# A change to a kernel

A Trainium2 kernel in raw Bass. Each change is traced through the code before it is run; then its result is given, and at the end why.

## The inputs

From the reference program:

~~~python
kernel_name = 'mk_dlrm_tower_d1_rec_r8_40f16d'
~~~

The reference program's inputs, by name, type and shape:

~~~text
r_dense_output: float32 [512, 128]
ids: int32 [512, 26]
tbl_0: float32 [1000, 128]
tbl_1: float32 [12500, 128]
tbl_2: float32 [1250, 128]
tbl_3: float32 [1000, 128]
tbl_4: float32 [125000, 128]
tbl_5: float32 [1250, 128]
tbl_6: float32 [12500, 128]
tbl_7: float32 [1000, 128]
tbl_8: float32 [1000, 128]
tbl_9: float32 [1250, 128]
tbl_10: float32 [1250, 128]
tbl_11: float32 [12500, 128]
tbl_12: float32 [1250, 128]
tbl_13: float32 [1000, 128]
tbl_14: float32 [12500, 128]
tbl_15: float32 [1250, 128]
tbl_16: float32 [1250, 128]
tbl_17: float32 [1000, 128]
tbl_18: float32 [12500, 128]
tbl_19: float32 [1000, 128]
tbl_20: float32 [1250, 128]
tbl_21: float32 [1250, 128]
tbl_22: float32 [12500, 128]
tbl_23: float32 [1250, 128]
tbl_24: float32 [12500, 128]
tbl_25: float32 [12500, 128]
W_top1: float32 [607, 512]
b_top1: float32 [512]
W_top2: float32 [512, 256]
b_top2: float32 [256]
W_top3: float32 [256, 1]
~~~

## The kernel

This version passes the check below.

~~~python
from contextlib import ExitStack
import concourse.bass as bass
from concourse import mybir
F32 = mybir.dt.float32
F32R = mybir.dt.float32r
BF16 = mybir.dt.bfloat16
I32 = mybir.dt.int32
ALU = mybir.AluOpType
ACT = mybir.ActivationFunctionType
P = 128
D = 128
BATCH = 512
TILES = BATCH // P
ROWS = [1000, 12500, 1250, 1000, 125000, 1250, 12500, 1000, 1000, 1250, 1250, 12500, 1250, 1000, 12500, 1250, 1250,
        1000, 12500, 1000, 1250, 1250, 12500, 1250, 12500, 12500]
TABLES = len(ROWS)
SLOTS = 32
USED = TABLES + 1
H1, H2 = 512, 256
HOT_FROM = [(0, 0), (3, 0), (7, 0), (8, 0), (13, 0), (17, 0), (19, 0), (2, 0)]
ONEHOT = [f for f, _ in HOT_FROM]
FROM = [t * P for _, t in HOT_FROM]
NHOT = len(ONEHOT)
FULL = FROM.count(0)
ORDER = ONEHOT + [f for f in range(TABLES) if f not in ONEHOT]
HOT_IN = [sum(first <= t for _, first in HOT_FROM) for t in range(TILES)]
TP = 125
DEPTH = [ROWS[f] // TP for f in ONEHOT]
DEPTHS = (8, 10)
MAXDEPTH = max(DEPTHS)
PARTS = [[(0, d // 2), (d // 2, d)] if j == 0 else [(0, d)] for j, d in enumerate(DEPTH)]
PARTS_BEFORE = [sum(len(p) for p in PARTS[:j]) for j in range(NHOT + 1)]
BY_SCALAR = [2 if j % 3 == 1 else 1 for j in range(NHOT)]
SCALAR_BEFORE = [sum(BY_SCALAR[:j]) for j in range(NHOT + 1)]
HOT_BEFORE = [sum(DEPTH[:j]) - SCALAR_BEFORE[j] for j in range(NHOT + 1)]
SLOT_FEATURE = [0] + [1 + f for f in ORDER]
QUAD = 4
ROW_UNITS = [[range(q, min(q + QUAD, TABLES)) for q in range(HOT_IN[t], TABLES, QUAD)] for t in range(TILES)]
GROUPS = P // QUAD
CHUNK = 8
CHUNKS = GROUPS // CHUNK
PITCH = 128
GCOLS = USED - 1
GROWS = (QUAD - 1) * SLOTS + USED
PAIRS = USED * (USED - 1) // 2
KT = 3
KP = PAIRS // KT
GRAM_BANK_TILE = TILES - 2
WARM_UP = 11
RAW_RING, SPLIT_RING, IDS_RING, HOT_RING, X_RING = 3, 2, 3, 6, 4
HOT_S_RING = SPLIT_RING * max(BY_SCALAR)
def packed_blocks():
    half, b = 14, 7
    blocks = [((g0, 1, ng), (f0, 0, nf)) for g0, ng, f0, nf in
              [(half, USED - half, 0, half), (b, b, 0, b), (3 * b, USED - 3 * b, half, b)]]
    for r in range(1, b):
        m = sum(1 for i in range(4) if i * b + r < USED)
        blocks.append(((r, b, m), (0, b, r)))
    return blocks
def packed_pairs():
    return [(g0 + i * gs, f0 + i * fs + j)
            for (g0, gs, ng), (f0, fs, nf) in packed_blocks() for i in range(ng) for j in range(nf)]
def schedule():
    rows = [[("rows", t, u) for u in range(len(ROW_UNITS[t]))] for t in range(TILES)]
    gram = [[("gram", t, c) for c in range(CHUNKS)] for t in range(TILES)]
    early = rows[0] + rows[1]
    steps = [("hot", 0, 0)]
    for j in range(1, FULL):
        steps += [("hot", j, 0)] + early[j - 1:j] * (j < FULL - 2)
    steps += early[FULL - 3:FULL]
    late = [("hot", j, 0) for j in range(FULL, NHOT)]
    for step in (late, gram[0][0:2], early[FULL:FULL + 1], gram[0][2:3], early[FULL + 1:], gram[0][3:4], "turn 0",
                 gram[1], "pairs 0", "turn 1", "l1 0", "pairs 1", "l2 0", rows[2][:-1], "l3 0", rows[2][-1:], "l1 1",
                 gram[2], "turn 2", "l2 1", rows[3][:3], "pairs 2", rows[3][3:], "l3 1",
                 gram[3], "turn 3", "l1 2", "pairs 3", "l1 3", "l2 2", "l2 3", "l3 2", "l3 3"):
        if isinstance(step, str):
            kind, t = step.split()
            step = [(kind, int(t), 0)]
        steps += step
    return steps
STEPS = schedule()
X_UNITS = [s for s in STEPS if s[0] in ("hot", "rows", "pairs")]
X_INDEX = {s: n for n, s in enumerate(X_UNITS)}
def banks():
    at, n = [], 0
    for kind, _, _ in STEPS:
        if kind == "gram":
            n = 0
        elif kind in ("hot", "rows", "pairs"):
            at.append(n % X_RING)
            n += 1
    return at
X_BANK = banks()
BY_VECTOR = [s[0] == "pairs" or (s[0] == "rows" and n > X_INDEX[("hot", NHOT - 1, 0)] + 1 and s[2] % 2 == 1)
             for n, s in enumerate(X_UNITS)]
def copies(n, by_vector):
    return BY_VECTOR[:n].count(by_vector)
def in_gram_bank(before):
    chunks = [n for n, s in enumerate(s for s in STEPS if s[0] == "gram") if s in STEPS[:before] and n % 2 == 0]
    return chunks[-1] + 1 if chunks else 0
def units_for(t, c):
    before = STEPS[:STEPS.index(("gram", t, c))]
    return 1 + max([n for n, s in enumerate(X_UNITS) if s in before and
                    (c == 0 and (s[0] == "hot" and FROM[s[1]] <= t * P or s[:2] == ("rows", t)) or c % 2 == 0 and X_BANK[n] >= 2)] or [-1])
def build(nc, gather_ids, hot_ids, consts, tables, dense_t, w_dense, w_dense2, w_pairs, b1, w2, b2, w3, out):
    with ExitStack() as ctx:
        def sb(name, shape, dt=F32):
            return ctx.enter_context(nc.sbuf_tensor(name, shape, dt))
        def psum(name, shape, dt=F32):
            return ctx.enter_context(nc.psum_tensor(name, shape, dt))
        def sem(name):
            return ctx.enter_context(nc.semaphore(name))
        idx = sb("idx", [P, TILES, TABLES], I32)
        ident_s = sb("ident", [P, P])
        ident = ident_s[:]
        numbers = sb("numbers", [TP, 4 * MAXDEPTH])
        row_number, minus_row_number = [
            {d: numbers[:, (i + s) * MAXDEPTH:(i + s + 1) * MAXDEPTH] for i, d in enumerate(DEPTHS)} for s in (0, 2)]
        rows = sb("rows", [P, TILES, TABLES - HOT_IN[0], D])
        raw = sb("raw", [TP, RAW_RING, MAXDEPTH, D])
        hi = sb("hi", [TP, SPLIT_RING, MAXDEPTH, D], F32R)
        lo = sb("lo", [TP, SPLIT_RING, MAXDEPTH, D], F32R)
        ids_b = sb("ids_b", [TP, IDS_RING, BATCH], I32)
        hot = sb("hot", [TP, HOT_RING, BATCH], F32R)
        hot_s = sb("hot_s", [TP, HOT_S_RING, BATCH], F32R)
        distance = sb("distance", [TP, BATCH])
        zeros = sb("zeros", [P, BATCH // 2])
        dense = sb("dense", [P, BATCH])
        x_t = sb("x_t", [P, BATCH, SLOTS])
        prod = sb("prod", [P, 2, GCOLS, GROUPS])
        PW = 4 * 7 * (SLOTS + 1)
        prod_b = sb("prod_b", [P, PW])
        packed = sb("packed", [P, 2, PAIRS])
        z_t = sb("z_t", [P, 2, KT, P])
        wd = sb("wd", [P, H1])
        wd2 = sb("wd2", [P, H1])
        wds = sb("wds", [P, H1])
        wp = sb("wp", [P, KT, H1])
        w2s = sb("w2s", [P, H1 // P, H2])
        w3s = sb("w3s", [P, H2 // P])
        b2s = sb("b2s", [P, H2 // P])
        h1 = sb("h1", [P, 2, H1])
        h2 = sb("h2", [P, 2, H2])
        y = sb("y", [1, BATCH])
        ps_g = [psum(f"ps_g{i}", [P, CHUNK, PITCH]) for i in range(2)]
        ps_x = [psum(f"ps_x{i}", [P, BATCH])[:] for i in range(2)]
        ps_x += [ps_g[0][:, i * (CHUNK // 2):(i + 1) * (CHUNK // 2), :].rearrange("p c n -> p (c n)") for i in range(2)]
        ps_l23 = psum("ps_l23", [P, 512])
        ps_l1 = psum("ps_l1", [P, H1])
        ps_l23 = [ps_x[2] if t == GRAM_BANK_TILE else ps_l23[:] for t in range(TILES)]
        idx_in = sem("idx_in")
        numbers_in = sem("numbers_in")
        ident_in = sem("ident_in")
        raw_in = [[sem(f"raw_in{r}_{i}") for i in range(max(len(p) for p in PARTS[r::RAW_RING]))] for r in range(RAW_RING)]
        ids_in = [sem(f"ids_in{i}") for i in range(IDS_RING)]
        dense_in = sem("dense_in")
        wd_in = sem("wd_in")
        wp_in = sem("wp_in")
        w2_in = sem("w2_in")
        rows_in = [[sem(f"rows_in{t}_{u}") for u in range(len(ROW_UNITS[t]))] for t in range(TILES)]
        pad_set = sem("pad_set")
        dense_set = sem("dense_set")
        ones_set = sem("ones_set")
        prod_set = sem("prod_set")
        wd_summed = sem("wd_summed")
        hi_ready = sem("hi_ready")
        lo_ready = sem("lo_ready")
        hot_ready = sem("hot_ready")
        hot_used = sem("hot_used")
        hot_s_ready = sem("hot_s_ready")
        distance_ready = sem("distance_ready")
        zeros_set = sem("zeros_set")
        x_ready = sem("x_ready")
        x_copied = {False: sem("x_copied_by_scalar"), True: sem("x_copied_by_vector")}
        gram_ready = sem("gram_ready")
        gram_copied = sem("gram_copied")
        turned = sem("turned")
        pairs_packed = sem("pairs_packed")
        l1_ready = sem("l1_ready")
        h1_ready = sem("h1_ready")
        l2_ready = sem("l2_ready")
        h2_ready = sem("h2_ready")
        l3_ready = sem("l3_ready")
        y_ready = sem("y_ready")
        out_done = sem("out_done")
        def x_places(unit):
            kind, a, u = unit
            bank = ps_x[X_BANK[X_INDEX[unit]]]
            if kind == "hot":
                return x_t[:, FROM[a]:, 1 + a], bank[:, FROM[a]:]
            g = ROW_UNITS[a][u]
            return (x_t[:, a * P:(a + 1) * P, 1 + g[0]:1 + g[-1] + 1],
                    bank[:, 0:len(g) * P].rearrange("d (s b) -> d b s", b=P))
        NBLOCKS = len(packed_blocks())
        block = ctx.enter_context(nc.Block())
        @block.sync
        def _(sp):
            sp.dma_start(idx[:], gather_ids).then_inc(idx_in, 16)
            def load_table(j):
                if j >= RAW_RING:
                    sp.wait_ge(lo_ready, PARTS_BEFORE[j - RAW_RING + 1])
                for i, (a, b) in enumerate(PARTS[j]):
                    sp.dma_start(raw[:, j % RAW_RING, a:b, :],
                                 tables[ONEHOT[j]].rearrange("(p k) d -> p k d", p=TP)[:, a:b, :]
                                 ).then_inc(raw_in[j % RAW_RING][i], 16)
            def load_ids(j):
                if j >= IDS_RING:
                    sp.wait_ge(hot_ready, HOT_BEFORE[j - IDS_RING + 1])
                    sp.wait_ge(hot_s_ready, SCALAR_BEFORE[j - IDS_RING + 1])
                sp.dma_start(ids_b[:, j % IDS_RING, :],
                             hot_ids[j:j + 1, :].to_broadcast([TP, BATCH])).then_inc(ids_in[j % IDS_RING], 16)
            load_ids(0)
            sp.dma_start(numbers[:], consts[0:TP, P:]).then_inc(numbers_in, 16)
            load_table(0)
            for j in range(1, NHOT):
                load_table(j)
                load_ids(j)
                if j == 1:
                    sp.dma_start(ident_s[:], consts[:, 0:P]).then_inc(ident_in, 16)
                    sp.dma_start(dense[:], dense_t).then_inc(dense_in, 16)
                if j == NHOT - 1:
                    sp.dma_start(wd[:], w_dense).then_inc(wd_in, 16)
                    sp.dma_start(wd2[:], w_dense2).then_inc(wd_in, 16)
                    sp.dma_start(wp[0:KP, :, :], w_pairs.rearrange("(k p) n -> p k n", p=KP)).then_inc(wp_in, 16)
                    sp.dma_start(wp[KP:KP + 1, KT - 1, :], b1).then_inc(wp_in, 16)
                    sp.dma_start(w2s[:], w2.rearrange("(k p) n -> p k n", p=P)).then_inc(w2_in, 16)
                    sp.dma_start(w3s[:], w3).then_inc(w2_in, 16)
                    sp.dma_start(b2s[:], b2).then_inc(w2_in, 16)
            sp.wait_ge(y_ready, TILES)
            sp.dma_start(out, y[:]).then_inc(out_done, 16)
            sp.wait_ge(out_done, 16)
        @block.gpsimd
        def _(pool):
            pool.wait_ge(idx_in, 16)
            for t in range(TILES):
                for u, unit in enumerate(ROW_UNITS[t]):
                    for g in unit:
                        pool.indirect_dma_start(rows[:, t, g - HOT_IN[0], :], None, tables[ORDER[g]],
                                                bass.IndirectOffsetOnAxis(idx[:, t, g:g + 1], 0)
                                                ).then_inc(rows_in[t][u], 16)
        @block.tensor
        def _(pe):
            def x_bank(unit):
                n = X_INDEX[unit]
                chunks = in_gram_bank(STEPS.index(unit))
                if X_BANK[n] >= 2 and chunks:
                    pe.wait_ge(gram_copied, QUAD * chunks)
                if X_BANK[n] in X_BANK[:n]:
                    m = max(m for m in range(n) if X_BANK[m] == X_BANK[n])
                    pe.wait_ge(x_copied[BY_VECTOR[m]], copies(m + 1, BY_VECTOR[m]))
                return ps_x[X_BANK[n]]
            def hot_rows(j):
                bank = x_bank(("hot", j, 0))
                for k in range(DEPTH[j]):
                    for i, (a, b) in enumerate(PARTS[j]):
                        if k == a:
                            pe.wait_ge(hi_ready, PARTS_BEFORE[j] + i + 1)
                            pe.wait_ge(lo_ready, PARTS_BEFORE[j] + i + 1)
                    n, ks = HOT_BEFORE[j] + k, k - (DEPTH[j] - BY_SCALAR[j])
                    if ks < 0:
                        pe.wait_ge(hot_ready, n + 1)
                        one_hot = hot[:, n % HOT_RING, :]
                    else:
                        pe.wait_ge(hot_s_ready, SCALAR_BEFORE[j] + ks + 1)
                        one_hot = hot_s[:, (SCALAR_BEFORE[j] + ks) % HOT_S_RING, :]
                    pe.matmul(bank[:, FROM[j]:], hi[:, j % SPLIT_RING, k, :], one_hot[:, FROM[j]:],
                              start=(k == 0), stop=False)
                    last = pe.matmul(bank[:, FROM[j]:], lo[:, j % SPLIT_RING, k, :], one_hot[:, FROM[j]:],
                                     start=False, stop=(k == DEPTH[j] - 1))
                    if ks < 0:
                        last.then_inc(hot_used, 1)
                last.then_inc(x_ready, 1)
            def gathered_rows(t, u):
                bank = x_bank(("rows", t, u))
                pe.wait_ge(ident_in, 16)
                pe.wait_ge(rows_in[t][u], 16 * len(ROW_UNITS[t][u]))
                for i, g in enumerate(ROW_UNITS[t][u]):
                    last = pe.transpose(bank[:, i * P:(i + 1) * P], rows[:, t, g - HOT_IN[0], :], ident)
                last.then_inc(x_ready, 1)
            def gram(t, c):
                units = units_for(t, c)
                for by_vector in (False, True):
                    if copies(units, by_vector):
                        pe.wait_ge(x_copied[by_vector], copies(units, by_vector))
                if t == 0 and c == 0:
                    pe.wait_ge(pad_set, 1)
                    pe.wait_ge(dense_set, 1)
                x = x_t[:, t * P:(t + 1) * P, :].rearrange("d (i q) s -> d i q s", q=QUAD)
                n = t * CHUNKS + c
                if n >= 2:
                    pe.wait_ge(gram_copied, QUAD * (n - 1))
                for i in range(CHUNK):
                    last = pe.matmul(ps_g[n % 2][0:GROWS, i, 0:QUAD * GCOLS],
                                     x[:, c * CHUNK + i, :, :].rearrange("d q s -> d (q s)")[:, 0:GROWS],
                                     x[:, c * CHUNK + i, :, 1:USED], start=True, stop=True)
                last.then_inc(gram_ready, 1)
            def turn_pairs(t):
                bank = x_bank(("pairs", t, 0))
                pe.wait_ge(pairs_packed, NBLOCKS * (t + 1))
                for k in range(KT):
                    last = pe.transpose(bank[0:KP, k * P:(k + 1) * P], packed[:, t % 2, k * KP:(k + 1) * KP], ident)
                last.then_inc(x_ready, 1)
            def layer1(t):
                if t == 0:
                    pe.wait_ge(wd_summed, 1)
                    pe.wait_ge(wp_in, 32)
                    pe.wait_ge(ones_set, 1)
                if t >= 1:
                    pe.wait_ge(h1_ready, t)
                for k in range(-1, KT):
                    if k == 0:
                        pe.wait_ge(x_copied[True], copies(X_INDEX[("pairs", t, 0)] + 1, True))
                    for n in range(H1 // P):
                        o, cols = ps_l1[:, n * P:(n + 1) * P], slice(n * P, (n + 1) * P)
                        if k < 0:
                            pe.matmul(o, wds[:, cols], dense[:, t * P:(t + 1) * P], start=(n == 0), stop=False,
                                      skip_group_check=True)
                        else:
                            kp = KP + (k == KT - 1)
                            last = pe.matmul(o, wp[0:kp, k, cols], z_t[0:kp, t % 2, k, :], start=False,
                                             stop=(k == KT - 1), skip_group_check=True)
                last.then_inc(l1_ready, 1)
            def layer2(t):
                if t == 0:
                    pe.wait_ge(w2_in, 48)
                elif t == GRAM_BANK_TILE:
                    pe.wait_ge(gram_copied, QUAD * (CHUNKS * TILES - 1))
                else:
                    pe.wait_ge(y_ready, t - 1 if t - 1 == GRAM_BANK_TILE else t)
                pe.wait_ge(h1_ready, t + 1)
                for n in range(H2 // P):
                    for k in range(H1 // P):
                        last = pe.matmul(ps_l23[t][:, n * P:(n + 1) * P], w2s[:, k, n * P:(n + 1) * P],
                                         h1[:, t % 2, k * P:(k + 1) * P], start=(k == 0), stop=(k == H1 // P - 1))
                last.then_inc(l2_ready, 1)
            def layer3(t):
                pe.wait_ge(h2_ready, (H2 // P) * (t + 1))
                for k in range(H2 // P):
                    last = pe.matmul(ps_l23[t][0:1, 384:384 + P], w3s[:, k:k + 1], h2[:, t % 2, k * P:(k + 1) * P],
                                     start=(k == 0), stop=(k == H2 // P - 1))
                last.then_inc(l3_ready, 1)
            pe.wait_ge(zeros_set, 1)
            for _ in range(WARM_UP):
                pe.matmul(ps_l1[:], zeros[:].bitcast(BF16)[:, 0:P], zeros[:].bitcast(BF16), start=True, stop=True)
            for kind, a, u in STEPS:
                if kind == "hot":
                    hot_rows(a)
                elif kind == "rows":
                    gathered_rows(a, u)
                elif kind == "gram":
                    gram(a, u)
                elif kind != "turn":
                    {"pairs": turn_pairs, "l1": layer1, "l2": layer2, "l3": layer3}[kind](a)
        @block.scalar
        def _(act):
            def high_part(j):
                if j >= SPLIT_RING:
                    act.wait_ge(x_ready, X_INDEX[("hot", j - SPLIT_RING, 0)] + 1)
                for i, (a, b) in enumerate(PARTS[j]):
                    act.wait_ge(raw_in[j % RAW_RING][i], 16 * len([m for m in range(j % RAW_RING, j + 1, RAW_RING)
                                                                     if i < len(PARTS[m])]))
                    act.activation(hi[:, j % SPLIT_RING, a:b, :], raw[:, j % RAW_RING, a:b, :],
                                   ACT.Copy).then_inc(hi_ready, 1)
            def one_hot(j):
                act.wait_ge(ids_in[j % IDS_RING], 16 * (j // IDS_RING + 1))
                if j == 0:
                    act.wait_ge(numbers_in, 16)
                for ks in range(BY_SCALAR[j]):
                    k = DEPTH[j] - BY_SCALAR[j] + ks
                    n = SCALAR_BEFORE[j] + ks
                    if n >= 1:
                        act.wait_ge(hot_s_ready, n)
                    act.activation(distance[:, FROM[j]:], ids_b[:, j % IDS_RING, FROM[j]:], ACT.Abs,
                                   bias=minus_row_number[DEPTH[j]][:, k:k + 1]).then_inc(distance_ready, 1)
                    act.wait_ge(distance_ready, n + 1)
                    act.activation(hot_s[:, n % HOT_S_RING, FROM[j]:], distance[:, FROM[j]:], ACT.Relu, bias=1.0,
                                   scale=-2.0).then_inc(hot_s_ready, 1)
            def copy_x(unit):
                n = X_INDEX[unit]
                if BY_VECTOR[n]:
                    return
                act.wait_ge(x_ready, n + 1)
                to, bank = x_places(unit)
                act.activation(to, bank, ACT.Copy).then_inc(x_copied[False], 1)
            def copy_gram(t, c):
                if t >= 2 and c == 0:
                    act.wait_ge(turned, t - 1)
                n = t * CHUNKS + c
                if n == 0:
                    act.wait_ge(prod_set, 1)
                act.wait_ge(gram_ready, n + 1)
                for q in range(QUAD):
                    p = slice(q * SLOTS, min((q + 1) * SLOTS, GROWS))
                    act.activation(prod[p, t % 2, :, c * CHUNK:(c + 1) * CHUNK].rearrange("p g i -> p i g"),
                                   ps_g[n % 2][p, :, q * GCOLS:(q + 1) * GCOLS], ACT.Copy).then_inc(gram_copied, 1)
            def relu1(t):
                act.wait_ge(l1_ready, t + 1)
                if t >= 2:
                    act.wait_ge(l2_ready, t - 1)
                act.activation(h1[:, t % 2, :], ps_l1[:], ACT.Relu).then_inc(h1_ready, 1)
            def relu2(t):
                act.wait_ge(l2_ready, t + 1)
                if t == 0:
                    act.wait_ge(w2_in, 48)
                if t >= 2:
                    act.wait_ge(l3_ready, t - 1)
                for n in range(H2 // P):
                    act.activation(h2[:, t % 2, n * P:(n + 1) * P], ps_l23[t][:, n * P:(n + 1) * P], ACT.Relu,
                                   bias=b2s[:, n:n + 1]).then_inc(h2_ready, 1)
            high_part(0)
            one_hot(0)
            high_part(1)
            one_hot(1)
            for step in STEPS:
                kind, a, u = step
                if kind in ("hot", "rows"):
                    copy_x(step)
                    if kind == "hot" and a + 2 < NHOT:
                        high_part(a + 2)
                        one_hot(a + 2)
                elif kind == "gram":
                    copy_gram(a, u)
                elif kind == "l1":
                    relu1(a)
                elif kind == "l2":
                    relu2(a)
        @block.vector
        def _(dve):
            def low_part(j, i):
                a, b = PARTS[j][i]
                dve.wait_ge(hi_ready, PARTS_BEFORE[j] + i + 1)
                dve.tensor_tensor(lo[:, j % SPLIT_RING, a:b, :], raw[:, j % RAW_RING, a:b, :],
                                  hi[:, j % SPLIT_RING, a:b, :].bitcast(F32), ALU.subtract).then_inc(lo_ready, 1)
            def one_hot(j, a, b):
                dve.wait_ge(ids_in[j % IDS_RING], 16 * (j // IDS_RING + 1))
                for k in range(a, b):
                    n = HOT_BEFORE[j] + k
                    if n >= HOT_RING:
                        dve.wait_ge(hot_used, n - HOT_RING + 1)
                    dve.tensor_scalar(hot[:, n % HOT_RING, FROM[j]:], ids_b[:, j % IDS_RING, FROM[j]:],
                                      row_number[DEPTH[j]][:, k:k + 1], None,
                                      ALU.is_equal).then_inc(hot_ready, 1)
            def turn_gram(t):
                dve.wait_ge(gram_copied, QUAD * CHUNKS * (t + 1))
                if t >= 1:
                    dve.wait_ge(pairs_packed, NBLOCKS * t)
                dve.transpose(prod_b[:, 0:GCOLS * SLOTS], prod[:, t % 2, :, :].rearrange("p g i -> p (g i)")
                              ).then_inc(turned, 1)
                dve.wait_ge(turned, t + 1)
                if t >= 2:
                    dve.wait_ge(x_ready, X_INDEX[("pairs", t - 2, 0)] + 1)
                at = 0
                for (g0, gs, ng), (f0, fs, nf) in packed_blocks():
                    step = gs * SLOTS + fs
                    first = (g0 - 1) * SLOTS + f0
                    base = first // step * step if step > SLOTS else first - first % SLOTS
                    v = prod_b[:, base:base + ng * step].rearrange("p (m s) -> p m s", s=step)
                    o = packed[:, t % 2, at:at + ng * nf].rearrange("p (m s) -> p m s", s=nf)
                    dve.tensor_copy(o, v[:, :, first - base:first - base + nf]).then_inc(pairs_packed, 1)
                    at += ng * nf
            def copy_z(t):
                n = X_INDEX[("pairs", t, 0)]
                dve.wait_ge(x_ready, n + 1)
                if t == 0:
                    dve.wait_ge(ones_set, 1)
                if t >= 2:
                    dve.wait_ge(l1_ready, t - 1)
                dve.tensor_copy(z_t[0:KP, t % 2, :, :],
                                ps_x[X_BANK[n]][0:KP, 0:KT * P].rearrange("p (k b) -> p k b", b=P)
                                ).then_inc(x_copied[True], 1)
            def copy_y(t):
                dve.wait_ge(l3_ready, t + 1)
                dve.tensor_copy(y[:, t * P:(t + 1) * P], ps_l23[t][0:1, 384:384 + P]).then_inc(y_ready, 1)
            def copy_x(unit):
                n = X_INDEX[unit]
                if not BY_VECTOR[n]:
                    return
                dve.wait_ge(x_ready, n + 1)
                to, bank = x_places(unit)
                dve.tensor_copy(to, bank).then_inc(x_copied[True], 1)
            dve.memset(zeros[:], 0.0).then_inc(zeros_set, 1)
            dve.memset(x_t[:, :, USED:SLOTS], 0.0).then_inc(pad_set, 1)
            dve.wait_ge(numbers_in, 16)
            one_hot(0, 0, 3)
            low_part(0, 0)
            one_hot(0, 3, 4)
            low_part(0, 1)
            one_hot(0, 4, DEPTH[0] - BY_SCALAR[0])
            for j in range(1, NHOT):
                low_part(j, 0)
                one_hot(j, 0, DEPTH[j] - BY_SCALAR[j])
            dve.wait_ge(dense_in, 16)
            dve.tensor_copy(x_t[:, :, 0].rearrange("d (t i q) -> d t i q", t=TILES, q=QUAD),
                            dense[:].rearrange("d (t q i) -> d t i q", t=TILES, q=QUAD)).then_inc(dense_set, 1)
            dve.memset(prod[96:P, :, :, :], 0.0).then_inc(prod_set, 1)
            dve.memset(z_t[96:P, :, KT - 1, :], 1.0).then_inc(ones_set, 1)
            dve.wait_ge(wd_in, 32)
            dve.tensor_tensor(wds[:], wd[:], wd2[:], ALU.add).then_inc(wd_summed, 1)
            for step in STEPS:
                kind, a, _ = step
                if kind in ("hot", "rows"):
                    copy_x(step)
                elif kind == "turn":
                    turn_gram(a)
                elif kind == "pairs":
                    copy_z(a)
                elif kind == "l3":
                    copy_y(a)
def kernel(**inputs):
    import numpy as np
    import concourse.bacc as bacc
    from concourse import mybir as mb
    from concourse.bass_utils import run_bass_kernel_spmd as run
    nc = bacc.Bacc("TRN2", target_bir_lowering=False, num_devices=1)
    ids = np.ascontiguousarray(inputs["ids"])
    w1 = np.ascontiguousarray(inputs["W_top1"])
    number = {}
    for f in range(USED):
        for g in range(f + 1, USED):
            number[f, g] = D + len(number)
    order = [number[tuple(sorted((SLOT_FEATURE[g], SLOT_FEATURE[f])))] for g, f in packed_pairs()]
    consts = np.zeros((P, P + 4 * MAXDEPTH), np.float32)
    consts[:, 0:P] = np.eye(P, dtype=np.float32)
    for i, depth in enumerate(DEPTHS):
        for p in range(TP):
            for k in range(depth):
                consts[p, P + i * MAXDEPTH + k] = p * depth + k
                consts[p, P + (i + 2) * MAXDEPTH + k] = -(p * depth + k)
    placed = ids.reshape(TILES, QUAD, GROUPS, TABLES).transpose(0, 2, 1, 3).reshape(BATCH, TABLES)
    data = {
        "gather_ids": placed[:, ORDER].reshape(TILES, P, TABLES).transpose(1, 0, 2),
        "hot_ids": placed[:, ONEHOT].T,
        "consts": consts,
        "dense_t": np.asarray(inputs["r_dense_output"]).T,
        "w_dense": w1[0:D],
        "w_dense2": w1[D + PAIRS:],
        "w_pairs": w1[order],
        "b1": np.asarray(inputs["b_top1"]).reshape(1, H1),
        "w2": inputs["W_top2"],
        "b2": np.asarray(inputs["b_top2"]).reshape(H2 // P, P).T,
        "w3": np.asarray(inputs["W_top3"]).reshape(H2 // P, P).T,
    }
    for f in range(TABLES):
        data[f"tbl_{f}"] = inputs[f"tbl_{f}"]
    arrays, ap = {}, {}
    for name, a in data.items():
        a = np.ascontiguousarray(a)
        arrays[f"in_{name}"] = a
        ap[name] = nc.dram_tensor(f"in_{name}", a.shape, mb.dt.from_np(a.dtype), kind="ExternalInput").ap()
    o = nc.dram_tensor("out_0", (1, BATCH), mb.dt.float32, kind="ExternalOutput").ap()
    build(nc, ap["gather_ids"], ap["hot_ids"], ap["consts"], [ap[f"tbl_{f}"] for f in range(TABLES)], ap["dense_t"],
          ap["w_dense"], ap["w_dense2"], ap["w_pairs"], ap["b1"], ap["w2"], ap["b2"], ap["w3"], o)
    r = run(nc, [arrays], core_ids=[0])
    return r.results[0]["out_0"].reshape(BATCH, 1)
~~~

## The check

Each version is built for the chip and then run in the instruction-level simulator with its race detector on. The run must end, and the outputs must be finite and agree with the reference within bounds. A version can fail by a data race, a semaphore race, a deadlock, NaN or inf, wrong values, a read of memory that it has not written, or a refusal by the build. The simulator fills memory that was never written with NaN and refuses most reads of bytes that still belong to an earlier tile. The race detector takes semaphore waits and drains, with what follows from them, as order. Queue order serves between TensorE's matmuls and transposes, except in the row-tile case below; on another engine it does not order a compute instruction's write after an earlier compute instruction's read, whatever the distance. It also counts as data races, when nothing orders them, two engines on one PSUM bank and 32-partition quadrant, reads included; two matmuls from different row tiles of one tiling mode into one bank and quadrant; and two Pool instructions in which different Q7 cores both read or both write the same 16 partitions, the cores being counted from each operand's start partition. A wait on an engine's compute instruction covers its earlier compute instructions. Most reads of SBUF or PSUM bytes last written under another tensor's name are refused, padding included.

## Change 1, to the kernel above

~~~diff
--- before.py
+++ after.py
@@ -17,7 +17,7 @@
 SLOTS = 32
 USED = TABLES + 1
 H1, H2 = 512, 256
-HOT_FROM = [(0, 0), (3, 0), (7, 0), (8, 0), (13, 0), (17, 0), (19, 0), (2, 0)]
+HOT_FROM = [(0, 0), (3, 0), (7, 0), (8, 0), (13, 0), (17, 0), (19, 0), (2, 0), (5, 3)]
 ONEHOT = [f for f, _ in HOT_FROM]
 FROM = [t * P for _, t in HOT_FROM]
 NHOT = len(ONEHOT)
@@ -36,6 +36,7 @@
 SLOT_FEATURE = [0] + [1 + f for f in ORDER]
 QUAD = 4
 ROW_UNITS = [[range(q, min(q + QUAD, TABLES)) for q in range(HOT_IN[t], TABLES, QUAD)] for t in range(TILES)]
+LAST_BY_VECTOR = 2
 GROUPS = P // QUAD
 CHUNK = 8
 CHUNKS = GROUPS // CHUNK
@@ -71,8 +72,8 @@
     late = [("hot", j, 0) for j in range(FULL, NHOT)]
     for step in (late, gram[0][0:2], early[FULL:FULL + 1], gram[0][2:3], early[FULL + 1:], gram[0][3:4], "turn 0",
                  gram[1], "pairs 0", "turn 1", "l1 0", "pairs 1", "l2 0", rows[2][:-1], "l3 0", rows[2][-1:], "l1 1",
-                 gram[2], "turn 2", "l2 1", rows[3][:3], "pairs 2", rows[3][3:], "l3 1",
-                 gram[3], "turn 3", "l1 2", "pairs 3", "l1 3", "l2 2", "l2 3", "l3 2", "l3 3"):
+                 gram[2], "turn 2", "l2 1", rows[3][:3], "pairs 2", rows[3][3:],
+                 gram[3], "turn 3", "l1 2", "pairs 3", "l3 1", "l1 3", "l2 2", "l2 3", "l3 2", "l3 3"):
         if isinstance(step, str):
             kind, t = step.split()
             step = [(kind, int(t), 0)]
@@ -82,19 +83,21 @@
 X_UNITS = [s for s in STEPS if s[0] in ("hot", "rows", "pairs")]
 X_INDEX = {s: n for n, s in enumerate(X_UNITS)}
 def banks():
-    at, n = [], 0
-    for kind, _, _ in STEPS:
+    at, run = [], 0
+    for kind, _, _ in STEPS + [("gram", TILES, 0)]:
         if kind == "gram":
-            n = 0
+            at += [(n - run + 2) % X_RING for n in range(run)]
+            run = 0
         elif kind in ("hot", "rows", "pairs"):
-            at.append(n % X_RING)
-            n += 1
+            run += 1
     return at
 X_BANK = banks()
 BY_VECTOR = [s[0] == "pairs" or (s[0] == "rows" and n > X_INDEX[("hot", NHOT - 1, 0)] + 1 and s[2] % 2 == 1)
              for n, s in enumerate(X_UNITS)]
 def copies(n, by_vector):
     return BY_VECTOR[:n].count(by_vector)
+def copied_by(chunks, by_vector):
+    return chunks // CHUNKS * LAST_BY_VECTOR if by_vector else chunks * QUAD - chunks // CHUNKS * LAST_BY_VECTOR
 def in_gram_bank(before):
     chunks = [n for n, s in enumerate(s for s in STEPS if s[0] == "gram") if s in STEPS[:before] and n % 2 == 0]
     return chunks[-1] + 1 if chunks else 0
@@ -148,6 +151,7 @@
         ps_l23 = psum("ps_l23", [P, 512])
         ps_l1 = psum("ps_l1", [P, H1])
         ps_l23 = [ps_x[2] if t == GRAM_BANK_TILE else ps_l23[:] for t in range(TILES)]
+        ps_l2 = [[ps_x[3] if t == TILES - 1 and n else ps_l23[t] for n in range(H2 // P)] for t in range(TILES)]
         idx_in = sem("idx_in")
         numbers_in = sem("numbers_in")
         ident_in = sem("ident_in")
@@ -173,7 +177,7 @@
         x_ready = sem("x_ready")
         x_copied = {False: sem("x_copied_by_scalar"), True: sem("x_copied_by_vector")}
         gram_ready = sem("gram_ready")
-        gram_copied = sem("gram_copied")
+        gram_copied = {False: sem("gram_copied_by_scalar"), True: sem("gram_copied_by_vector")}
         turned = sem("turned")
         pairs_packed = sem("pairs_packed")
         l1_ready = sem("l1_ready")
@@ -191,6 +195,11 @@
             g = ROW_UNITS[a][u]
             return (x_t[:, a * P:(a + 1) * P, 1 + g[0]:1 + g[-1] + 1],
                     bank[:, 0:len(g) * P].rearrange("d (s b) -> d b s", b=P))
+        def gram_places(n, q):
+            t, c = divmod(n, CHUNKS)
+            p = slice(q * SLOTS, min((q + 1) * SLOTS, GROWS))
+            return (prod[p, t % 2, :, c * CHUNK:(c + 1) * CHUNK].rearrange("p g i -> p i g"),
+                    ps_g[n % 2][p, :, q * GCOLS:(q + 1) * GCOLS])
         NBLOCKS = len(packed_blocks())
         block = ctx.enter_context(nc.Block())
         @block.sync
@@ -244,7 +253,7 @@
                 n = X_INDEX[unit]
                 chunks = in_gram_bank(STEPS.index(unit))
                 if X_BANK[n] >= 2 and chunks:
-                    pe.wait_ge(gram_copied, QUAD * chunks)
+                    pe.wait_ge(gram_copied[False], copied_by(chunks, False))
                 if X_BANK[n] in X_BANK[:n]:
                     m = max(m for m in range(n) if X_BANK[m] == X_BANK[n])
                     pe.wait_ge(x_copied[BY_VECTOR[m]], copies(m + 1, BY_VECTOR[m]))
@@ -288,7 +297,9 @@
                 x = x_t[:, t * P:(t + 1) * P, :].rearrange("d (i q) s -> d i q s", q=QUAD)
                 n = t * CHUNKS + c
                 if n >= 2:
-                    pe.wait_ge(gram_copied, QUAD * (n - 1))
+                    pe.wait_ge(gram_copied[False], copied_by(n - 1, False))
+                    if n % CHUNKS == 1:
+                        pe.wait_ge(gram_copied[True], copied_by(n - 1, True))
                 for i in range(CHUNK):
                     last = pe.matmul(ps_g[n % 2][0:GROWS, i, 0:QUAD * GCOLS],
                                      x[:, c * CHUNK + i, :, :].rearrange("d q s -> d (q s)")[:, 0:GROWS],
@@ -324,18 +335,18 @@
                 if t == 0:
                     pe.wait_ge(w2_in, 48)
                 elif t == GRAM_BANK_TILE:
-                    pe.wait_ge(gram_copied, QUAD * (CHUNKS * TILES - 1))
+                    pe.wait_ge(gram_copied[False], copied_by(CHUNKS * TILES - 1, False))
                 else:
                     pe.wait_ge(y_ready, t - 1 if t - 1 == GRAM_BANK_TILE else t)
                 pe.wait_ge(h1_ready, t + 1)
                 for n in range(H2 // P):
                     for k in range(H1 // P):
-                        last = pe.matmul(ps_l23[t][:, n * P:(n + 1) * P], w2s[:, k, n * P:(n + 1) * P],
+                        last = pe.matmul(ps_l2[t][n][:, n * P:(n + 1) * P], w2s[:, k, n * P:(n + 1) * P],
                                          h1[:, t % 2, k * P:(k + 1) * P], start=(k == 0), stop=(k == H1 // P - 1))
-                last.then_inc(l2_ready, 1)
+                    last.then_inc(l2_ready, 1)
             def layer3(t):
-                pe.wait_ge(h2_ready, (H2 // P) * (t + 1))
                 for k in range(H2 // P):
+                    pe.wait_ge(h2_ready, (H2 // P) * t + (k + 1 if t == TILES - 1 else H2 // P))
                     last = pe.matmul(ps_l23[t][0:1, 384:384 + P], w3s[:, k:k + 1], h2[:, t % 2, k * P:(k + 1) * P],
                                      start=(k == 0), stop=(k == H2 // P - 1))
                 last.then_inc(l3_ready, 1)
@@ -389,23 +400,22 @@
                 if n == 0:
                     act.wait_ge(prod_set, 1)
                 act.wait_ge(gram_ready, n + 1)
-                for q in range(QUAD):
-                    p = slice(q * SLOTS, min((q + 1) * SLOTS, GROWS))
-                    act.activation(prod[p, t % 2, :, c * CHUNK:(c + 1) * CHUNK].rearrange("p g i -> p i g"),
-                                   ps_g[n % 2][p, :, q * GCOLS:(q + 1) * GCOLS], ACT.Copy).then_inc(gram_copied, 1)
+                for q in range(QUAD - LAST_BY_VECTOR if c == CHUNKS - 1 else QUAD):
+                    to, block = gram_places(n, q)
+                    act.activation(to, block, ACT.Copy).then_inc(gram_copied[False], 1)
             def relu1(t):
                 act.wait_ge(l1_ready, t + 1)
                 if t >= 2:
-                    act.wait_ge(l2_ready, t - 1)
+                    act.wait_ge(l2_ready, (H2 // P) * (t - 1))
                 act.activation(h1[:, t % 2, :], ps_l1[:], ACT.Relu).then_inc(h1_ready, 1)
             def relu2(t):
-                act.wait_ge(l2_ready, t + 1)
                 if t == 0:
                     act.wait_ge(w2_in, 48)
                 if t >= 2:
                     act.wait_ge(l3_ready, t - 1)
                 for n in range(H2 // P):
-                    act.activation(h2[:, t % 2, n * P:(n + 1) * P], ps_l23[t][:, n * P:(n + 1) * P], ACT.Relu,
+                    act.wait_ge(l2_ready, (H2 // P) * t + (n + 1 if t == TILES - 1 else H2 // P))
+                    act.activation(h2[:, t % 2, n * P:(n + 1) * P], ps_l2[t][n][:, n * P:(n + 1) * P], ACT.Relu,
                                    bias=b2s[:, n:n + 1]).then_inc(h2_ready, 1)
             high_part(0)
             one_hot(0)
@@ -441,7 +451,15 @@
                                       row_number[DEPTH[j]][:, k:k + 1], None,
                                       ALU.is_equal).then_inc(hot_ready, 1)
             def turn_gram(t):
-                dve.wait_ge(gram_copied, QUAD * CHUNKS * (t + 1))
+                n = CHUNKS * (t + 1)
+                dve.wait_ge(gram_ready, n)
+                if t == 0:
+                    dve.wait_ge(prod_set, 1)
+                for q in range(QUAD - LAST_BY_VECTOR, QUAD):
+                    to, block = gram_places(n - 1, q)
+                    dve.tensor_copy(to, block).then_inc(gram_copied[True], 1)
+                for by_vector in (False, True):
+                    dve.wait_ge(gram_copied[by_vector], copied_by(n, by_vector))
                 if t >= 1:
                     dve.wait_ge(pairs_packed, NBLOCKS * t)
                 dve.transpose(prod_b[:, 0:GCOLS * SLOTS], prod[:, t % 2, :, :].rearrange("p g i -> p (g i)")
~~~

### Trace

1. The diff, hunk by hunk.
- `HOT_FROM` gains `(5, 3)`: NHOT 9, FROM[8]=384, DEPTH[8]=10, HOT_IN=[8,8,8,9].
- `LAST_BY_VECTOR = 2` is new.
- The schedule moves "l3 1" to after "pairs 3".
- `banks()` now numbers X banks backward from each gram; a sentinel closes the last run.
- `copied_by` is new. `ps_l2` puts tile 3, n=1 in ps_x[3].
- `gram_copied` becomes two semaphores, and `gram_places` is shared.
- x_bank, gram and layer2 waits are rewritten. l2_ready rises once per n, and layer3 waits per k for tile 3.
- Scalar copies only q=0,1 of chunk c=3; relu1 and relu2 waits are rescaled.
- Vector copies q=2,3 of chunk c=3 inside turn_gram.

2. New table's shapes. ORDER[8]=5 and ROWS[5]=1250=125*10. For t<3, rows units start at g=8 and the first covers slots 9..12. For t=3 they are 9,13,17,21 and the single 25, so five units still. `rows[:, t, g - HOT_IN[0], :]` runs 0..17 inside 18 columns. `x_t[:, 384:, 9]` is written by hot 8, and slot 9 of tiles 0..2 by rows. Every slot has exactly one writer. SBUF sizes do not change.

3. New table's rings. load_table(8) uses raw slot 2 and waits lo_ready PARTS_BEFORE[6], so part 5 is consumed. high_part(8) waits raw_in[2][0] at 16*3 for tables 2,5,8, and x_ready for hot 6, which frees hi slot 0. The lo writer waits hi_ready, hence hot 6 too. SCALAR_BEFORE is 0,1,3,4,5,7,8,9,11. Index 11 in hot_s goes to slot 3, last used by index 7, which is hot 5. Hot 5 is finished once hot 6 is. `hot` is held by hot_used. The ids slot waits hot_ready HOT_BEFORE[6] and hot_s_ready 8, covering both readers.

4. Can the ninth table hang? Scalar prepares j=8 after copying hot 6; hot 6 needs only tables up to 6. Vector's low_part(8) waits that scalar step, and its first six one-hots wait hot_used from hot 7, whose inputs come earlier; the last three wait hot_used from hot 8's own first matmuls, which need only one-hots written before them. PE reaches hot 8 after rows 1 unit 2. No circle forms.

5. The first X run: hot0, hot1, e0, hot2, e1, hot3, e2, hot4, e3, hot5, e4, hot6, hot7, e5, e6, e7, hot8, so 17 units. Bank = (n-15)%4: n=0→1, 1→2, 12→1, 13→2, 14→3, 15→0, 16→1. Could gram(0,0) overwrite an uncopied ps_x[2] or ps_x[3]? units_for gives 15: last bank≥2 unit is n=14, and the tile-0 inputs end at n=12. It waits for 15 copies. The outstanding e7 and hot 8 sit in banks 0 and 1, separate tensors, and write tiles 1 and 3 of x_t.

6. Later runs. e8 and e9 are runs of one, bank 1 each, waiting for the previous bank-1 copy. pairs0, pairs1, rows2[0..4] get 3,0,1,2,3,0,1. rows3[0..2], pairs2, rows3[3..4] get 0,1,2,3,0,1. pairs3 gets 1 through the sentinel. Gram(3,0) takes the last rows3 unit, so hot 8 (n=16) and pairs2 are covered on both copy counters. Gram(1,0) likewise waits through e9.

7. `copied_by` against the increments. Scalar gives 4+4+4+2=14 per tile, vector 2. pairs0 in bank 3 has chunks=7: 28-2=26, and scalar has 14+12=26 after chunk 6. Gram n=5 waits False 14 and True 2: chunk 3 by both. n=6 waits False 18: chunk 4. n=9 waits False 28 and True 4; n=13 waits False 42 and True 6. Vector's gram copies only read ps_g[1], since c=3 is always odd; thus the False-only waits for ps_g[0] leave none of these copies out.

8. Two readers of ps_g[1]. Scalar takes partitions 0..63, vector 64..95 and 96..122. The Trainium skill's "PSUM — Partial Sum Buffer" has collisions go by bank and 32-partition quadrant, so these are disjoint. The operands are PSUM in, SBUF out, [32 or 27, 8, 26] on both sides; legal for VectorE. PE's next write there is n+2, gated on both semaphores.

9. Vector's writes to prod. At t=0 it waits prod_set after its own memset of partitions 96..127. At t=2 the overwritten prod buffer was read by transpose 0, and `dve.wait_ge(turned, t + 1)` already waited for that. Before the transpose both counters are awaited: 14(t+1) and 2(t+1), so its own copies are complete too. That matters, since the skill's "VectorE: DVE Perf Modes" says the automatic DRAIN after every DVE op does not make same-engine read-after-write safe. The local name `block` shadows only within each helper.

10. Does the vector copy create a cycle? PE at n=5 needs turn 0's copies; vector is there after table work, dense and weight loads, and needs only gram_ready 4. PE at n=9 needs turn 1; before it vector runs copy_z(0), whose PE transpose precedes. At n=13, turn 2 needs only gram_ready 12 first. The tail: turn 3 needs scalar's tile-3 copies, scalar needs turned 2; pairs3 needs turn 3. PE gives l1 2 first, needing h1_ready 2 from relu1(1), already issued. All proceed.

11. Moved "l3 1". It needs h2_ready 4 from relu2(1), and nothing writes ps_l23 between l2 1 and it. copy_y(1) follows copy_z(3) on vector; copy_z(3) waits l1_ready 2, not l3. relu2(3) waits l3_ready 2, relu2(2) waits 1; both precede on PE.

12. l2_ready now rises 2 per tile. relu1(2) waits 2, relu1(3) waits 4: tiles 0 and 1 read. relu2(0..2) waits 2,4,6; relu2(3) waits 7 then 8. These agree.

13. Tile 3's split bank. l2 2 waits False 60-6=54=3*14+12, so chunk 14 has left both banks of ps_g[0]; pairs2's bank 3 copy was awaited at gram(3,0). So ps_x[3] is free when l2 3 writes columns 128..255. n=0 goes to ps_l23, which waits y_ready 2. relu2(3) n=0 reads ps_l23 while PE writes ps_x[3]: different banks. l3 2 writes ps_x[2] after h2_ready 6, while scalar is on ps_l23 or ps_x[3]. l3 3 k=0 writes ps_l23 after h2_ready 7, when the scalar read of that bank is over; n=1's read is in ps_x[3]. k=1 waits 8. copy_y(2) reads ps_x[2], touched by no one else then.

14. Hot 8's matmuls: N=128 at columns 384.. of one bank, start at k=0 only, copy of the same columns. The bank's previous contents were copied per x_bank.

15. Weighing: no fault was found. The riskiest access is vector's read of ps_g[1] in turn_gram against PE's refill, closed by `pe.wait_ge(gram_copied[True], copied_by(n - 1, True))`; next is tile 3's use of ps_x[3], closed by the wait for 54. The forecast is a pass.

Verdict before the run: it passes the check (chance of passing: 90 in 100).

### Result

The version passed the check.

## Why change 1 passed

A near version failed with a data race:

~~~text
PsumBankConflict: PSUM bank conflict (core 0): PE WRITE(ps_l23) and the earlier Activation READ(ps_l23) both use PSUM bank 6, partitions 0-31, and nothing orders them: the earlier instruction is Activation instruction #84 and engine PE is only synchronized with Activation instructions through #83.
Prior Instruction I-1198 : ACT Activation wait:S[l2_ready]>=2 out=[dt.float32@h2_set+128:[[512, 128], [1, 128]]] in=[dt.float32@ps_l23_set+128:[[512, 128], [1, 128]], dt.float32@b2s_set+1:[[2, 128], [1, 1]], 1, 0] func=ActivationFunctionType.Relu  update:S[h2_ready]++1
[cut]
~~~

From that version to this one:

~~~diff
--- before.py
+++ after.py
@@ -347,5 +347,5 @@
             def layer3(t):
                 for k in range(H2 // P):
-                    pe.wait_ge(h2_ready, (H2 // P) * t + k + 1)
+                    pe.wait_ge(h2_ready, (H2 // P) * t + (k + 1 if t == TILES - 1 else H2 // P))
                     last = pe.matmul(ps_l23[t][0:1, 384:384 + P], w3s[:, k:k + 1], h2[:, t % 2, k * P:(k + 1) * P],
                                      start=(k == 0), stop=(k == H2 // P - 1))
@@ -415,5 +415,5 @@
                     act.wait_ge(l3_ready, t - 1)
                 for n in range(H2 // P):
-                    act.wait_ge(l2_ready, (H2 // P) * t + (n + 1 if ps_l2[t][0] is not ps_l2[t][1] else H2 // P))
+                    act.wait_ge(l2_ready, (H2 // P) * t + (n + 1 if t == TILES - 1 else H2 // P))
                     act.activation(h2[:, t % 2, n * P:(n + 1) * P], ps_l2[t][n][:, n * P:(n + 1) * P], ACT.Relu,
                                    bias=b2s[:, n:n + 1]).then_inc(h2_ready, 1)
~~~

The easiest place to break is the finer handshake between layer 2, relu2 and layer 3. For tiles 0 to 2, `ps_l2[t][0]` and `ps_l2[t][1]` name the same bank, and layer 3 writes its columns 384 onward. So layer 3 may start only after both relu2 reads. The line that keeps this is `pe.wait_ge(h2_ready, (H2 // P) * t + (k + 1 if t == TILES - 1 else H2 // P))`, which gives 2, 4 and 6.

The near version waited for `(H2 // P) * t + k + 1`, which is 1 for tile 0 at k=0. That covers only the first relu2. The message names the second one: it waits `l2_ready` >= 2, reads `ps_l23` from +128 and is Activation #84, while PE is synchronized only through #83. The PE write is likely layer 3 of tile 0. Disjoint columns do not help: the message and the PSUM page both judge by bank and quadrant, reads included.

Tile 3 may use 7 then 8, because its second half lies in `ps_x[3]`. The other differing line gives the same values in both versions: 2, 4, 6, then 7 and 8.

On a chip. No chip run of this version is shown, and a pass in the simulator leaves that open.

The trace in hindsight. The forecast was right. Steps 11 to 13 decided it: layer 3 of tile 1 waits for `h2_ready` 4, that of tile 2 for 6, and that of tile 3 for 7 then 8 with its halves in two banks. The trace never stated the value 2 for tile 0, where the near version broke, and it ranked the vector read of `ps_g[1]` and tile 3's use of `ps_x[3]` as riskiest. The pass settles the vector copy's order against PE's refill and the moved "l3 1" for the simulator.

To carry over. When a wait is split into finer steps, check for each tile whether the pieces still share a PSUM bank and quadrant. Where they do, the next engine's write must wait for the last read, even at other columns.
